# A change to a kernel

A Trainium2 kernel in raw Bass. Each change is traced through the code before it is run; then its result is given, and at the end why.

## The kernel

This version passes the check below. Parts that the changes do not touch are left out, as marked.

~~~python
from contextlib import ExitStack
import concourse.bass as bass
from concourse import mybir
F32 = mybir.dt.float32
F32R = mybir.dt.float32r
I32 = mybir.dt.int32
ALU = mybir.AluOpType
ACT = mybir.ActivationFunctionType
AX = mybir.AxisListType
P = 128
B, S, D = 8, 256, 256
N = B * S
TT = N // P
QT = S // P
KC = D // P
# ... lines 16 to 21 left out
E, F = 8, 1024
# ... lines 23 to 31 left out
def wait(eng, sem, value):
    if isinstance(value, int) and value <= 0:
        return
    eng.wait_ge(sem, value)
def wait_apart(eng, sem, value, passed):
    eng.wait_ge(sem, value)
    eng.sem_inc(passed, 1)
def semaphores(nc, ctx):
# ... lines 40 to 43 left out
    def sem(name):
        taken.append(nc.alloc_semaphore(name))
        return taken[-1]
    ctx.callback(clear)
    return sem
def split_matmul(pe, out, lhs, rhs, start, stop):
    pe.matmul(out, lhs[0], rhs[0], start=start, stop=False)
    pe.matmul(out, lhs[1], rhs[0], start=False, stop=False)
    return pe.matmul(out, lhs[0], rhs[1], start=False, stop=stop)
# ... lines 53 to 55 left out
def attention_phase(nc, layer, shared, dram):
    x, ident, tanh_g = shared["x"], shared["ident"], shared["tanh_g"]
    tg = tanh_g[:, layer:layer + 1]
    with ExitStack() as ctx:
        def sb(name, shape, dt=F32):
            return ctx.enter_context(nc.sbuf_tensor(f"{name}_a{layer}", shape, dt))
        def ps(name, shape):
            return ctx.enter_context(nc.psum_tensor(f"{name}_a{layer}", shape, F32))
        new_sem = semaphores(nc, ctx)
        def sem(name):
            return new_sem(f"{name}_a{layer}")
# ... lines 67 to 94 left out
        x_ld = [sem("x_ld0"), sem("x_ld1")]
        wq_ld, wk_ld, wv_ld, wo_ld = (sem(n) for n in ("wq_ld", "wk_ld", "wv_ld", "wo_ld"))
        ctx_ld = [sem(f"ctx_ld{i}") for i in range(2)]
        q_ld, k_ld = ([sem(f"{n}{i}") for i in range(3)] for n in ("q_ld", "k_ld"))
        w_hi, w_split, ctx_hi, ctx_split, xt_hi, ot_hi = (
            sem(n) for n in ("w_hi", "w_split", "ctx_hi", "ctx_split", "xt_hi", "ot_hi"))
        m_ld = sem("m_ld")
        pool_const, tgbo_ready = sem("pool_const"), sem("tgbo_ready")
        ln_stats, ln_mean, ln_eps, ln_rstd, xn_ready, bias_added = (
            sem(n) for n in ("ln_stats", "ln_mean", "ln_eps", "ln_rstd", "xn_ready", "bias_added"))
        xt_ps, xt_ready, q_ps, q_evac, k_ps, k_evac, q_round, k_round = (
            sem(n) for n in ("xt_ps", "xt_ready", "q_ps", "q_evac", "k_ps", "k_evac", "q_round", "k_round"))
        v_ps, v_done, s_ps, max_done, mt_ps, mt_ready = (
            sem(n) for n in ("v_ps", "v_done", "s_ps", "max_done", "mt_ps", "mt_ready"))
        st_ps, prob_ready, pv_ps, head_out, turned, sum_inv, o_ready = (
            sem(n) for n in ("st_ps", "prob_ready", "pv_ps", "head_out", "turned", "sum_inv", "o_ready"))
        ot_ps, ot_ready, out_ps, x_done = (sem(n) for n in ("ot_ps", "ot_ready", "out_ps", "x_done"))
        gate_ld, r_stat, r_mean, r_eps, r_rstd_ready, xr_ready, xr_stored, x_stored = (
            sem(n) for n in ("gate_ld", "r_stat", "r_mean", "r_eps", "r_rstd_ready", "xr_ready", "xr_stored", "x_stored"))
        rt_ps, rt_ready, lg_ps, lg_done = (sem(n) for n in ("rt_ps", "rt_ready", "lg_ps", "lg_done"))
# ... lines 115 to 188 left out
        def _(pool):
            def normalise_rows(b):
                pool.wait_ge(ln_mean, b * QT + QT)
                pool.tensor_scalar(var_eps[:, :], mean_var[:, :, 1], EPS, None, ALU.add).then_inc(ln_eps, 1)
# ... lines 193 to 196 left out
                for q in range(QT):
                    pool.tensor_scalar(xn[:, q, :], x[:, b * QT + q, :], mean_var[:, q, 0:1], rstd[:, q:q + 1],
                                       ALU.subtract, ALU.mult).then_inc(xn_ready, 1)
            def add_bias(b):
                pool.wait_ge(xn_ready, b * QT + QT)
                pool.wait_ge(tgbo_ready, 1)
                pool.tensor_tensor(x_tiles(b), x_tiles(b), spread(tgbo[:, :], 1, QT), ALU.add).then_inc(bias_added, 1)
            def router_rows(b):
                pool.wait_ge(r_mean, b * QT + QT)
                pool.tensor_scalar(r_var_eps[:, :], r_mean_var[:, :, 1], EPS, None, ALU.add).then_inc(r_eps, 1)
# ... lines 207 to 209 left out
                for q in range(QT):
                    t = b * QT + q
                    pool.tensor_scalar(xr[:, t, :], x[:, t, :], r_mean_var[:, q, 0:1], r_rstd[:, q:q + 1],
                                       ALU.subtract, ALU.mult).then_inc(xr_ready, 1)
# ... lines 214 to 331 left out
        def _(dve):
# ... lines 333 to 342 left out
            def values(b):
# ... lines 344 to 348 left out
                dve.tensor_tensor(v[b % 3][:, :, :, 0:HD], ps_lin[:, :].rearrange("p (k h d) -> p k h d", k=QT, d=HD),
                                  spread(bv[:, :].rearrange("p (h d) -> p h d", d=HD), 1, QT), ALU.add).then_inc(v_done, 1)
# ... lines 351 to 359 left out
            def normalise(b, u):
# ... lines 361 to 367 left out
                dve.tensor_tensor(o[:, :, u * P:(u + 1) * P].rearrange("p q (h d) -> p q h d", d=HD),
                                  turned_heads[:, :, :, 0:HD], spread(rsum[:, :, :], 3, HD), ALU.mult).then_inc(o_ready, 1)
            def residual(b):
                dve.wait_ge(out_ps, b + 1)
                dve.wait_ge(bias_added, b + 1)
                dve.scalar_tensor_tensor(x_tiles(b), ps_lin[:, :].rearrange("p (q d) -> p q d", q=QT), tg, x_tiles(b),
                                         ALU.mult, ALU.add).then_inc(x_done, 1)
# ... lines 375 to 383 left out
            def router_logits(b):
# ... lines 385 to 389 left out
                if layer:
                    dve.tensor_tensor(logits[:, tiles, :], lg, spread(gate_b[:, :], 1, QT), ALU.add).then_inc(lg_done, 1)
                else:
                    dve.tensor_copy(logits[:, tiles, :], lg).then_inc(lg_done, 1)
            def weights_first():
# ... lines 395 to 398 left out
                dve.tensor_scalar(tgbo[:, :], bo[:, :], tg, None, ALU.mult).then_inc(tgbo_ready, 1)
# ... lines 400 to 443 left out
        def _(pe):
            def turn(src, bank):
                for q in range(QT):
                    for k in range(KC):
                        ins = pe.transpose(bank[:, k * S + q * P:k * S + (q + 1) * P], src[:, q, k * P:(k + 1) * P], ident[:, :])
# ... lines 449 to 471 left out
            def heads_project(w, src, done):
                for c in range(KC):
                    for k in range(KC):
                        ins = split_matmul(pe, ps_lin[:, c * S:(c + 1) * S], [part[:, k, c * P:(c + 1) * P] for part in w],
                                           [part[:, k, :] for part in src], k == 0, k == KC - 1)
                ins.then_inc(done, 1)
            def token_major(src, w, done):
                for q in range(QT):
                    for k in range(KC):
                        ins = split_matmul(pe, ps_lin[:, q * D:(q + 1) * D], [part[:, k, q * P:(q + 1) * P] for part in src],
# ... lines 482 to 516 left out
            def max_transpose(b):
                pe.wait_ge(max_done, b * H + H)
                bank = ps_max[0][:, :, :].rearrange("p q s -> p (q s)")
                for q in range(QT):
                    ins = pe.transpose(bank[:, q * P:(q + 1) * P], mx[:, q, :], ident[:, :])
# ... lines 522 to 647 left out
def constants_phase(nc, shared, dram):
    with ExitStack() as ctx:
        gates = ctx.enter_context(nc.sbuf_tensor("gates_sb", [P, 4], F32))
        sem = semaphores(nc, ctx)
        odd = ctx.enter_context(nc.sbuf_tensor("odd", [P, 1], I32))
        g_ld, zeroed, ident_ready, tanh_done, odd_ready = (
            sem(n) for n in ("g_ld", "zeroed", "ident_ready", "tanh_done", "odd_ready"))
# ... lines 655 to 659 left out
        def _(dve):
# ... lines 661 to 664 left out
            dve.tensor_scalar(shared["odd_head"][:, 0:1], odd[:, :], -1.0, 1.0, ALU.mult, ALU.add).then_inc(odd_ready, 1)
# ... lines 666 to 668 left out
        def _(act):
            act.wait_ge(g_ld, 16)
            act.activation(shared["tanh_g"][:, :], gates[:, :], ACT.Tanh).then_inc(tanh_done, 1)
# ... lines 672 to 688 left out
def expert_buffers(nc, ctx, layer):
    sem = semaphores(nc, ctx)
    def sb(name, shape, dt=F32):
        return ctx.enter_context(nc.sbuf_tensor(f"{name}_w{layer}", shape, dt))
    def pair(name, shape):
        return [sb(f"{name}{i}", shape) for i in range(2)]
    buffers = {"w1_raw": pair("w1_raw", [P, KC * F + (0 if layer else FC)]),
               "w2_raw": pair("w2_raw", [P, FC * D + (0 if layer else D)]),
               "w1_ld": [sem(f"w1_ld{i}_w{layer}") for i in range(2)], "w2_ld": [sem(f"w2_ld{i}_w{layer}") for i in range(2)]}
    buffers["comb"] = sb("comb", [P, TT, E])
    if layer:
        buffers["out_added"] = sem("out_added_w1")
# ... lines 701 to 707 left out
def route_phase(nc, layer, shared, dram, buffers):
    x, ident = shared["x"], shared["ident"]
    tg = shared["tanh_g"][:, 2 + layer:3 + layer]
    with ExitStack() as ctx:
        def sb(name, shape, dt=F32):
            return ctx.enter_context(nc.sbuf_tensor(f"{name}_r{layer}", shape, dt))
        def ps(name, shape):
            return ctx.enter_context(nc.psum_tensor(f"{name}_r{layer}", shape, F32))
        new_sem = semaphores(nc, ctx)
        def sem(name):
            return new_sem(f"{name}_r{layer}")
# ... lines 719 to 729 left out
        earlier, first, end = sb("earlier", [P, E, E]), sb("first", [P, E]), sb("end", [P, E])
# ... lines 731 to 743 left out
        const = sem("const")
        comb_ready, comb_stored, noop_scaled = (sem(n) for n in ("comb_ready", "comb_stored", "noop_scaled"))
        step, exp_in, exp_done, chosen_ready, rank_ps, slots_ready, stored, tables_ready, token_ps, blocks_ready = (
            sem(n) for n in ("step", "exp_in", "exp_done", "chosen_ready", "rank_ps", "slots_ready", "stored", "tables_ready",
# ... lines 748 to 758 left out
        def _(pool):
# ... lines 760 to 763 left out
            else:
                out_dst = dram["out"][0:N, :].rearrange("(t p) d -> p t d", p=P)
                for c in range(TT // CT):
                    tiles = slice(c * CT, c * CT + CT)
                    pool.wait_ge(noop_scaled, c * CT + CT)
                    pool.dma_start(out_dst[:, tiles, :], xn[:, tiles, :], accum_op=ALU.add).then_inc(buffers["out_added"], 16)
# ... lines 770 to 799 left out
        def _(dve):
# ... lines 801 to 805 left out
            dve.tensor_scalar(token_no[:, :], shared["token_no"][:, :], float(-N), None, ALU.add).then_inc(const, 1)
            dve.tensor_scalar(parity[:, :], shared["lane_no"][:, 0:HALVES], 1, None, ALU.bitwise_and).then_inc(const, 1)
            dve.wait_ge(const, 7)
            dve.tensor_scalar(dummy[:, :], parity[:, :], float(P), row_no[:, 0:1], ALU.mult, ALU.add).then_inc(const, 1)
            dve.tensor_scalar(exp_rank[:, :], exp_no[:, :], -1.0, float(E), ALU.mult, ALU.add).then_inc(const, 1)
# ... lines 811 to 813 left out
            if layer:
# ... lines 815 to 818 left out
                dve.tensor_reduce(diff[:, :], expo[:, :, :], AX.X, ALU.add).then_inc(step, 1)
# ... lines 820 to 822 left out
                dve.tensor_tensor(scaled[:, :, :], expo[:, :, :], spread(ratio[:, :], 2, E), ALU.mult).then_inc(step, 1)
# ... lines 824 to 826 left out
            for i in range(2):
                src = score2 if i else score
                if i:
                    dve.scalar_tensor_tensor(score2[:, :, :], one_hot[0][:, :, :], -3e38, score[:, :, :], ALU.mult,
                                             ALU.add).then_inc(step, 1)
# ... lines 832 to 837 left out
                dve.tensor_tensor(valid[:, :, :], tmp[:, :, :], spread(exp_rank[:, :], 1, TT), ALU.mult).then_inc(step, 1)
# ... lines 839 to 848 left out
            if layer == 1:
                for i in range(2):
                    dve.tensor_scalar(col[i][:, :], top[i][:, :], 0.0, None, ALU.is_gt).then_inc(step, 1)
                    dve.wait_ge(step, n + 2 * i + 1)
                    dve.tensor_tensor(one_hot[i][:, :, :], one_hot[i][:, :, :], spread(col[i][:, :], 2, E),
                                      ALU.mult).then_inc(step, 1)
                    dve.wait_ge(step, n + 2 * i + 2)
                n += 4
            dve.tensor_tensor(chosen[:, :, :], one_hot[0][:, :, :], one_hot[1][:, :, :], ALU.add).then_inc(chosen_ready, 1)
            if layer == 0:
                dve.tensor_tensor(diff[:, :], top[1][:, :], top[0][:, :], ALU.subtract).then_inc(exp_in, 1)
                dve.wait_ge(exp_done, 1)
                dve.tensor_scalar(den[:, :], ratio[:, :], 1.0, None, ALU.add).then_inc(step, 1)
# ... lines 862 to 864 left out
                dve.tensor_tensor(wt[1][:, :], ratio[:, :], wt[0][:, :], ALU.mult).then_inc(step, 1)
# ... lines 866 to 868 left out
            for i in range(2):
                dve.tensor_scalar(weight[i][:, :], weights[i][:, :], tg, None, ALU.mult).then_inc(step, 1)
            n += 2
            dve.wait_ge(step, n)
            dve.tensor_tensor(tmp[:, :, :], one_hot[0][:, :, :], spread(weight[0][:, :], 2, E), ALU.mult).then_inc(step, 1)
            dve.tensor_tensor(valid[:, :, :], one_hot[1][:, :, :], spread(weight[1][:, :], 2, E), ALU.mult).then_inc(step, 1)
            dve.wait_ge(step, n + 2)
            dve.tensor_tensor(buffers["comb"][:, :, :], tmp[:, :, :], valid[:, :, :], ALU.add).then_inc(comb_ready, 1)
# ... lines 877 to 879 left out
            if layer == 0:
                dve.tensor_scalar(count[:, :], ps_cnt[:, :], float(SB - 1), None, ALU.add).then_inc(step, 1)
# ... lines 882 to 887 left out
                dve.tensor_tensor(earlier[:, :, :], earlier[:, :, :], spread(blocks_f[:, :], 1, E), ALU.mult).then_inc(step, 1)
                dve.wait_ge(step, n + 4)
                dve.tensor_reduce(first[:, :], earlier[:, :, :], AX.X, ALU.add).then_inc(step, 1)
                dve.wait_ge(step, n + 5)
                dve.tensor_scalar(base[:, :], first[:, :], float(SB), float(-SLOTS), ALU.mult, ALU.add).then_inc(step, 1)
                dve.tensor_tensor(end[:, :], first[:, :], blocks_f[:, :], ALU.add).then_inc(step, 1)
                dve.wait_ge(step, n + 7)
                n += 7
                dve.tensor_tensor(place[:, :, :], ps_rank[:, :, :], spread(base[:, :], 1, TT), ALU.add).then_inc(step, 1)
# ... lines 897 to 899 left out
                dve.tensor_reduce(blk_expert[:, :], past[:, :, :], AX.X, ALU.add).then_inc(step, 1)
                dve.wait_ge(step, n + 3)
                dve.tensor_scalar(blk_row[:, :], blk_expert[:, :], float(E - 1), float(P), ALU.min, ALU.mult).then_inc(step, 1)
                dve.wait_ge(step, n + 4)
                dve.tensor_scalar(shared["block_row"][:, :], blk_row[:, :], row_no[:, 0:1], None, ALU.add).then_inc(blocks_ready, 1)
                n += 4
            else:
                dve.tensor_scalar(base[:, :], exp_no[:, :], float(SB), float(-SLOTS), ALU.mult, ALU.add).then_inc(step, 1)
                dve.tensor_scalar(valid[:, :, :], ps_rank[:, :, :], float(SB), None, ALU.is_lt).then_inc(step, 1)
                dve.tensor_scalar(first[:, :], exp_no[:, :], float(E - 1), None, ALU.is_lt).then_inc(step, 1)
                dve.wait_ge(step, n + 3)
                dve.tensor_tensor(tmp[:, :, :], ps_rank[:, :, :], spread(base[:, :], 1, TT), ALU.add).then_inc(step, 1)
                dve.tensor_tensor(valid[:, :, :], valid[:, :, :], spread(first[:, :], 1, TT), ALU.mult).then_inc(step, 1)
                dve.wait_ge(step, n + 5)
                dve.tensor_tensor(place[:, :, :], tmp[:, :, :], valid[:, :, :], ALU.mult).then_inc(step, 1)
                n += 6
            dve.wait_ge(step, n)
            for i in range(2):
                dve.tensor_tensor(tmp[:, :, :], one_hot[i][:, :, :], place[:, :, :], ALU.mult).then_inc(step, 1)
                dve.wait_ge(step, n + 3 * i + 1)
                dve.tensor_reduce(col[i][:, :], tmp[:, :, :], AX.X, ALU.add).then_inc(step, 1)
                dve.wait_ge(step, n + 3 * i + 2)
                dve.tensor_scalar(slot[i][:, :], col[i][:, :], float(SLOTS), None, ALU.add).then_inc(slots_ready, 1)
                if i == 0:
                    dve.sem_inc(step, 1)
            n += 5
            dve.wait_ge(slots_ready, 2)
            for i in range(2):
                dve.tensor_scalar(quotient[:, i, :], slot[i][:, :], P.bit_length() - 1, None,
                                  ALU.arith_shift_right).then_inc(step, 1)
                dve.tensor_scalar(remainder[:, i, :], slot[i][:, :], P - 1, None,
                                  ALU.bitwise_and).then_inc(step, 1)
            dve.wait_ge(step, n + 4)
            dve.tensor_copy(half_of[:, :, :], quotient[:, :, :]).then_inc(step, 1)
            dve.tensor_copy(lane_of[:, :, :], remainder[:, :, :]).then_inc(step, 1)
            dve.wait_ge(step, n + 6)
            n += 6
            for i in range(2):
                if i:
                    dve.wait_ge(tables_ready, i)
                dve.tensor_tensor(is_half[:, :, :], spread(half_no[:, :], 1, TT), spread(half_of[:, i, :], 2, HALVES),
                                  ALU.is_equal).then_inc(step, 1)
                dve.tensor_tensor(is_lane[i][:, :, :], spread(lane_no[:, :], 1, TT), spread(lane_of[:, i, :], 2, P),
                                  ALU.is_equal).then_inc(step, 1)
                dve.wait_ge(step, n + 2)
                n += 2
                dve.tensor_tensor(token_at[i][:, :, :], is_half[:, :, :], spread(token_no[:, :], 2, HALVES),
                                  ALU.mult).then_inc(tables_ready, 1)
            if layer == 0:
                dve.tensor_tensor(buffers["block_is"][:, :, :], spread(exp_no[:, :], 1, L0_BLOCKS), spread(blk_expert[:, :], 2, E),
                                  ALU.is_equal).then_inc(step, 1)
                n += 1
            dve.wait_ge(step, n)
            dve.wait_ge(token_ps, 1)
            dve.scalar_tensor_tensor(unused[:, :], ps_token[:, :], 0.0, dummy[:, :], ALU.is_equal, ALU.mult).then_inc(step, 1)
            dve.wait_ge(step, n + 1)
            dve.scalar_tensor_tensor(shared["token_of"][:, :], unused[:, :], float(N), ps_token[:, :], ALU.add,
                                     ALU.add).then_inc(step, 1)
            dve.wait_ge(step, n + 2)
def expert_phase(nc, layer, shared, dram, buffers):
    ident = shared["ident"]
    blocks = E - 1 if layer else L0_BLOCKS
    RB = 4
    W = D + E
    with ExitStack() as ctx:
        def sb(name, shape, dt=F32):
            return ctx.enter_context(nc.sbuf_tensor(f"{name}_e{layer}", shape, dt))
        def ps(name, shape):
            return ctx.enter_context(nc.psum_tensor(f"{name}_e{layer}", shape, F32))
        new_sem = semaphores(nc, ctx)
        def sem(name):
            return new_sem(f"{name}_e{layer}")
        w1_raw, w2_raw, w1_ld, w2_ld = (buffers[n] for n in ("w1_raw", "w2_raw", "w1_ld", "w2_ld"))
        w1 = [[sb(f"w1_{i}{j}", [P, KC, FC, P], F32R) for j in range(2)] for i in range(2)]
        w2 = [[sb(f"w2_{i}{j}", [P, FC, D], F32R) for j in range(2)] for i in range(2)]
        b1 = [sb(f"b1_{i}", [P, FC]) for i in range(2)]
        b2 = [sb(f"b2_{i}", [P, D]) for i in range(2)]
        xe = [sb(f"xe{i}", [P, QT, W]) for i in range(2)]
        xe_t = [[sb(f"xe_t{i}{j}", [P, KC, SB], F32R) for j in range(2)] for i in range(2)]
        hid = [sb(f"hid{i}", [P, 2, SB]) for i in range(2)]
        h = [[sb(f"h{i}{j}", [P, FC, SB], F32R) for j in range(2)] for i in range(2)]
        y = [sb(f"y{i}", [P, QT, D]) for i in range(2)]
        slot_weight = sb("slot_weight", [P, blocks, QT])
# ... lines 983 to 989 stand in the diff
        xe_ld, y_out = ([sem(f"{n}{i}") for i in range(2)] for n in ("xe_ld", "y_out"))
# ... lines 991 to 996 stand in the diff
        block = ctx.enter_context(nc.Block())
        @block.sync
        def _(sp):
            if layer:
                def load_weights(b):
                    if b + 2 < blocks:
                        sp.wait_ge(w1_ready, b + 1)
                        sp.dma_start(w1_raw[b % 2][:, :], dram["w1"][(b + 2) * P:(b + 3) * P, :]).then_inc(w1_ld[b % 2], 16)
                    if b + 1 < blocks:
                        wait(sp, w2_ready, b)
                        sp.dma_start(w2_raw[(b + 1) % 2][:, :],
                                     dram["w2"][(b + 1) * P:(b + 2) * P, :]).then_inc(w2_ld[(b + 1) % 2], 16)
                for b in range(blocks):
                    load_weights(b)
            for b in (blocks - 2, blocks - 1):
                sp.wait_ge(y_out[b % 2], loaded(b, QT))
        @block.gpsimd
        def _(pool):
            def load_x(b):
                if b >= blocks:
                    return
                wait(pool, xe_ready, b - 1)
                for q in range(QT):
                    t = b * QT + q
                    pool.indirect_dma_start(
                        out=xe[b % 2][:, q, :], out_offset=None, in_=dram["xw"],
                        in_offset=bass.IndirectOffsetOnAxis(ap=shared["token_of"][:, t:t + 1], axis=0)).then_inc(xe_ld[b % 2], 16)
            def load_w1(b):
                if b < blocks:
                    pool.wait_ge(w1_ready, b - 1)
                    gather_weights(pool, "w1", buffers, shared, dram, b)
            def load_w2(b):
                if b < blocks:
# ... lines 1030 to 1042 stand in the diff
            load_x(0)
            load_x(1)
            if layer:
                load_x(2)
                for b in range(blocks):
                    load_x(b + 3)
                    add_to_tokens(b)
            else:
                for b in range(blocks):
                    load_w1(b + 2)
                    load_w2(b + 1)
                    load_x(b + 2)
                    if b >= 2:
                        add_to_tokens(b - 2)
                add_to_tokens(blocks - 2)
                add_to_tokens(blocks - 1)
        @block.scalar
        def _(act):
            def w1_high(b, k):
                if k == 0:
                    act.wait_ge(w1_ld[b % 2], loaded(b))
                    wait(act, h_ps, (b - 1) * NP)
                act.activation(w1[b % 2][0][:, k, :, :], w1_raw[b % 2][:, k * F:(k + 1) * F].rearrange("p (j f) -> p j f", j=FC),
                               ACT.Copy).then_inc(w1_hi, 1)
            def w2_high(b, k):
                if k == 0:
                    act.wait_ge(w2_ld[b % 2], loaded(b))
                    wait(act, y_ps, b - 1)
                js = slice(k * FC // 2, (k + 1) * FC // 2)
                act.activation(w2[b % 2][0][:, js, :], w2_raw[b % 2][:, 0:FC * D].rearrange("p (j d) -> p j d", d=D)[:, js, :],
                               ACT.Copy).then_inc(w2_hi, 1)
            def hidden(b, jp):
                act.wait_ge(h_ps, b * NP + jp + 1)
                wait(act, h_ready, b * NP + jp - 1)
                if layer:
                    act.activation(hid[jp % 2][:, :, :], ps_h[jp % RB][:, :, :], ACT.Relu).then_inc(hid_ready, 1)
                else:
                    for j in range(2):
                        ins = act.activation(hid[jp % 2][:, j, :], ps_h[jp % RB][:, j, :], ACT.Gelu,
# ... lines 1082 to 1107 stand in the diff
                    hidden(b, jp)
            if layer == 0:
                weigh(blocks - 2)
                weigh(blocks - 1)
        @block.vector
        def _(dve):
            def w1_low(b, k):
                dve.wait_ge(w1_hi, b * KC + k + 1)
                ins = dve.tensor_tensor(w1[b % 2][1][:, k, :, :],
                                        w1_raw[b % 2][:, k * F:(k + 1) * F].rearrange("p (j f) -> p j f", j=FC),
                                        w1[b % 2][0][:, k, :, :].bitcast(F32), ALU.subtract)
                if k == KC - 1:
                    if layer == 0:
                        ins = dve.tensor_copy(b1[b % 2][:, :], w1_raw[b % 2][:, KC * F:KC * F + FC])
                    ins.then_inc(w1_ready, 1)
            def w2_low(b, k):
                dve.wait_ge(w2_hi, b * 2 + k + 1)
                js = slice(k * FC // 2, (k + 1) * FC // 2)
                ins = dve.tensor_tensor(w2[b % 2][1][:, js, :],
                                        w2_raw[b % 2][:, 0:FC * D].rearrange("p (j d) -> p j d", d=D)[:, js, :],
                                        w2[b % 2][0][:, js, :].bitcast(F32), ALU.subtract)
                if k == 1:
                    if layer == 0:
                        ins = dve.tensor_copy(b2[b % 2][:, :], w2_raw[b % 2][:, FC * D:FC * D + D])
                    ins.then_inc(w2_ready, 1)
            def hidden_parts(b, jp):
                js = slice(2 * jp, 2 * jp + 2)
                dve.wait_ge(hid_ready, b * NP + jp + 1)
                wait(dve, y_ps, b - 1)
                dve.tensor_copy(h[b % 2][0][:, js, :], hid[jp % 2][:, :, :]).then_inc(h_hi, 1)
                dve.wait_ge(h_hi, b * NP + jp + 1)
# ... lines 1139 to 1144 stand in the diff
                        dve.wait_ge(y_out[b % 2], loaded(b - 2, QT))
                    for q in range(QT):
                        ins = dve.tensor_scalar(y[b % 2][:, q, :], ps_y[b % 2][:, q, :], slot_weight[:, b, q:q + 1], None, ALU.mult)
                    ins.then_inc(y_ready, 1)
                else:
# ... lines 1150 to 1155 stand in the diff
                    dve.tensor_copy(slot_weight[:, b, :], xe[b % 2][:, :, D + b])
                else:
                    dve.tensor_tensor(by_expert[:, :, :], xe[b % 2][:, :, D:D + E], spread(buffers["block_is"][:, b, :], 1, QT),
                                      ALU.mult).then_inc(picked, 1)
                    dve.wait_ge(picked, b + 1)
# ... lines 1161 to 1177 stand in the diff
                    output(b - 1)
            output(blocks - 1)
        @block.tensor
        def _(pe):
            def turn(b):
                pe.wait_ge(xe_ld[b % 2], loaded(b, QT))
                wait(pe, xe_ready, b - 1)
                for q in range(QT):
                    rows = xe[b % 2][:, q, 0:D].rearrange("p (d k) -> p k d", k=KC)
                    for k in range(KC):
                        ins = pe.transpose(ps_x[b % 2][:, k, q * P:(q + 1) * P], rows[:, k, :], ident[:, :])
                ins.then_inc(xe_ps, 1)
            def first_product(b):
                pe.wait_ge(xe_ready, b + 1)
                pe.wait_ge(w1_ready, b + 1)
                for jp in range(NP):
                    wait(pe, hid_ready, b * NP + jp + 1 - RB)
                    for j in range(2):
                        for k in range(KC):
# ... lines 1197 to 1213 stand in the diff
                first_product(b)
                second_product(b - 1)
            second_product(blocks - 1)
def program(nc, dram):
    with ExitStack() as ctx:
        def sb(name, shape, dt=F32):
            return ctx.enter_context(nc.sbuf_tensor(name, shape, dt))
        shared = {
            "x": sb("x_sb", [P, TT, D]),
            "xr": sb("xr", [P, TT, D]),
            "logits": sb("logits", [P, TT, E]),
            "ident": sb("ident", [P, P]),
            "zeros": sb("zeros", [P, D]),
            "ones": sb("ones", [P, P], BF16),
            "before": sb("before", [P, P], BF16),
            "expert_no": sb("expert_no", [P, E], I32),
            "block_no": sb("block_no", [P, L0_BLOCKS], I32),
            "lane_no": sb("lane_no_i", [P, P], I32),
            "token_no": sb("token_no_i", [P, TT], I32),
            "token_of": sb("token_of", [P, HALVES], I32),
            "row_no": sb("row_no_i", [P, 1], I32),
            "tanh_g": sb("tanh_g", [P, 4]),
            "odd_head": sb("odd_head", [P, 2]),
            "block_row": sb("block_row", [P, L0_BLOCKS], I32),
        }
        constants_phase(nc, shared, dram)
        for layer in range(2):
            mine = {**dram, **{k[3:]: v for k, v in dram.items() if k.startswith(f"L{layer}_")}}
            attention_phase(nc, layer, shared, mine)
            with ExitStack() as experts:
                buffers = expert_buffers(nc, experts, layer)
                route_phase(nc, layer, shared, mine, buffers)
                expert_phase(nc, layer, shared, mine, buffers)
def kernel(**inputs):
    import numpy as np
    import concourse.bacc as bacc
    from concourse import mybir as mb
    from concourse.bass_utils import run_bass_kernel_spmd
    nc = bacc.Bacc("TRN2", target_bir_lowering=False, num_devices=1)
    def rows(a):
        return np.broadcast_to(a.reshape(1, -1), (P, a.size))
    def by_slot(a):
        return a.reshape(-1, 2, 2, HG, HD).transpose(0, 2, 1, 3, 4).reshape(-1, D)
    a = {"x": inputs["x"].reshape(N, D), "ctx_t": inputs["ctx_1024"].reshape(N, D).T,
         "gates": rows(np.concatenate([inputs["g_xattn"], inputs["g_ffn"]]))}
    for l in ("L0", "L1"):
        for n in "qkvo":
            a[f"{l}_w{n}"] = inputs[f"{l}_xattn_W{n}"].T
        for n in "qk":
            a[f"{l}_w{n}"] = by_slot(a[f"{l}_w{n}"])
            a[f"{l}_b{n}"] = by_slot(inputs[f"{l}_xattn_b{n}"]).reshape(KC, P).T
        for n in "vo":
            a[f"{l}_b{n}"] = rows(inputs[f"{l}_xattn_b{n}"])
    b2 = np.broadcast_to(inputs["L0_ffn_b2"].reshape(E, 1, D), (E, P, D)).reshape(-1, D)
    def by_chunk(w1):
        return w1.reshape(-1, P, FC).transpose(0, 2, 1).reshape(-1, KC * F)
    a["L0_w1"] = np.concatenate([by_chunk(inputs["L0_ffn_W1"]), inputs["L0_ffn_b1"].reshape(-1, FC)], axis=1)
    a["L0_w2"] = np.concatenate([inputs["L0_ffn_W2"].reshape(-1, FC * D), b2], axis=1)
    a["L1_w1"] = by_chunk(inputs["L1_ffn_experts_inter"])
    a["L1_w2"] = inputs["L1_ffn_experts_out"].reshape(-1, FC * D)
    a["L0_gate_w"] = inputs["L0_ffn_gate_w"]
    a["L1_gate_w"] = inputs["L1_ffn_router_w"].T
    a["L1_gate_b"] = rows(inputs["L1_ffn_router_b"])
    arrays = {k: np.ascontiguousarray(v) for k, v in a.items()}
    dram = {k: nc.dram_tensor(k, v.shape, mb.dt.from_np(v.dtype), kind="ExternalInput").ap() for k, v in arrays.items()}
    dram["x1"] = nc.dram_tensor("x1", (N + QT * P, D), F32, kind="Internal").ap()
    dram["xw"] = nc.dram_tensor("normalised_weighted", (N + QT * P, D + E), F32, kind="Internal").ap()
    dram["out"] = nc.dram_tensor("out", (N + QT * P, D), F32, kind="ExternalOutput").ap()
    program(nc, dram)
    result = run_bass_kernel_spmd(nc, [arrays], core_ids=[0])
    return result.results[0]["out"][0:N].reshape(B, S, D)
~~~

## The check

Each version is built for the chip and then run in the instruction-level simulator with its race detector on. The run must end, and the outputs must be finite and agree with the reference within bounds. A version can fail by a data race, a semaphore race, a deadlock, NaN or inf, wrong values, a read of memory that it has not written, or a refusal by the build. The simulator fills memory that was never written with NaN and refuses most reads of bytes that still belong to an earlier tile.

## Change 1, to the kernel above

~~~diff
--- before.py
+++ after.py
@@ -983,7 +983,8 @@
         if layer == 0:
             y_raw = [sb(f"y_raw{i}", [P, QT, D]) for i in range(2)]
             by_expert = sb("by_expert", [P, QT, E])
-            picked, y_biased = sem("picked"), sem("y_biased")
+            unread = sb("unread", [P, 1])
+            picked, y_biased, last_biased = sem("picked"), sem("y_biased"), sem("last_biased")
         ps_x = [ps(f"ps_x{i}", [P, KC, SB]) for i in range(2)]
         ps_h = [ps(f"ps_h{i}", [P, 2, SB]) for i in range(RB)]
         ps_y = [ps(f"ps_y{i}", [P, QT, D]) for i in range(2)]
@@ -991,6 +992,7 @@
         w1_hi, w1_ready, w2_hi, w2_ready, xe_ps, xe_hi, xe_ready, h_ps, hid_ready, h_hi, h_ready, y_ps, y_ready = (
             sem(n) for n in ("w1_hi", "w1_ready", "w2_hi", "w2_ready", "xe_ps", "xe_hi", "xe_ready", "h_ps",
                              "hid_ready", "h_hi", "h_ready", "y_ps", "y_ready"))
+        last_ps, last_ready = sem("last_ps"), sem("last_ready")
         NP = FC // 2
         def loaded(b, dmas=1):
             return 16 * dmas * (b // 2 + 1)
@@ -1030,13 +1032,16 @@
                     wait(pool, w2_ready, b - 1)
                     gather_weights(pool, "w2", buffers, shared, dram, b)
             def add_to_tokens(b):
-                pool.wait_ge(y_ready, b + 1)
+                if b < blocks - 1:
+                    pool.wait_ge(y_ready, b + 1)
                 if b:
                     pool.wait_ge(y_out[(b - 1) % 2], loaded(b - 1, QT))
                 elif layer:
                     pool.wait_ge(buffers["out_added"], 16 * (TT // CT))
                 for q in range(QT):
                     t = b * QT + q
+                    if b == blocks - 1:
+                        pool.wait_ge(last_ready, q + 1)
                     pool.indirect_dma_start(
                         out=dram["out" if layer else "x1"], out_offset=bass.IndirectOffsetOnAxis(ap=shared["token_of"][:, t:t + 1], axis=0),
                         in_=y[b % 2][:, q, :], in_offset=None, compute_op=ALU.add).then_inc(y_out[b % 2], 16)
@@ -1082,26 +1087,35 @@
                                              bias=b1[b % 2][:, 2 * jp + j:2 * jp + j + 1])
                     ins.then_inc(hid_ready, 1)
             def weigh(b):
-                act.wait_ge(y_biased, b + 1)
+                if b < blocks - 1:
+                    act.wait_ge(y_biased, b + 1)
                 if b >= 2:
                     act.wait_ge(y_out[b % 2], loaded(b - 2, QT))
                 for q in range(QT):
+                    if b == blocks - 1:
+                        act.wait_ge(last_biased, q + 1)
                     ins = act.activation(y[b % 2][:, q, :], y_raw[b % 2][:, q, :], ACT.Copy, scale=slot_weight[:, b, q:q + 1])
-                ins.then_inc(y_ready, 1)
+                    if b == blocks - 1:
+                        ins.then_inc(last_ready, 1)
+                if b < blocks - 1:
+                    ins.then_inc(y_ready, 1)
             def inputs_high(b):
                 act.wait_ge(xe_ps, b + 1)
                 act.activation(xe_t[b % 2][0][:, :, :], ps_x[b % 2][:, :, :], ACT.Copy).then_inc(xe_hi, 1)
-            for k in range(KC):
-                w1_high(0, k)
+            for b in range(2):
+                for k in range(KC):
+                    w1_high(b, k)
+            if layer == 0:
+                act.activation(unread[:, :], shared["tanh_g"][:, 0:1], ACT.Gelu)
             inputs_high(0)
             for b in range(blocks):
                 for jp in range(NP):
                     if jp < KC:
-                        if b + 1 < blocks:
+                        if b and b + 1 < blocks:
                             w1_high(b + 1, jp)
                     else:
                         w2_high(b, jp - KC)
-                    if jp == NP - 1 and b + 1 < blocks:
+                    if jp == (NP - 1 if b else 1) and b + 1 < blocks:
                         inputs_high(b + 1)
                     if layer == 0 and jp == 0 and b >= 2:
                         weigh(b - 2)
@@ -1139,6 +1153,9 @@
                 dve.tensor_tensor(h[b % 2][1][:, js, :], hid[jp % 2][:, :, :], h[b % 2][0][:, js, :].bitcast(F32),
                                   ALU.subtract).then_inc(h_ready, 1)
             def output(b):
+                if b == blocks - 1:
+                    last_output(b)
+                    return
                 dve.wait_ge(y_ps, b + 1)
                 if layer:
                     if b >= 2:
@@ -1150,6 +1167,18 @@
                     wait(dve, y_ready, b - 1)
                     dve.tensor_tensor(y_raw[b % 2][:, :, :], ps_y[b % 2][:, :, :], spread(b2[b % 2][:, :], 1, QT),
                                       ALU.add).then_inc(y_biased, 1)
+            def last_output(b):
+                if layer:
+                    dve.wait_ge(y_out[b % 2], loaded(b - 2, QT))
+                else:
+                    dve.wait_ge(y_ready, b - 1)
+                for q in range(QT):
+                    dve.wait_ge(last_ps, q + 1)
+                    if layer:
+                        dve.tensor_scalar(y[b % 2][:, q, :], ps_y[(b + q) % 2][:, q, :], slot_weight[:, b, q:q + 1], None,
+                                          ALU.mult).then_inc(last_ready, 1)
+                    else:
+                        dve.tensor_tensor(y_raw[b % 2][:, q, :], ps_y[(b + q) % 2][:, q, :], b2[b % 2][:, :], ALU.add).then_inc(last_biased, 1)
             def inputs_low(b):
                 dve.wait_ge(xe_hi, b + 1)
                 if layer:
@@ -1161,17 +1190,18 @@
                     dve.tensor_reduce(slot_weight[:, b, :], by_expert[:, :, :], AX.X, ALU.add)
                 dve.tensor_tensor(xe_t[b % 2][1][:, :, :], ps_x[b % 2][:, :, :], xe_t[b % 2][0][:, :, :].bitcast(F32),
                                   ALU.subtract).then_inc(xe_ready, 1)
-            for k in range(KC):
-                w1_low(0, k)
+            for b in range(2):
+                for k in range(KC):
+                    w1_low(b, k)
             inputs_low(0)
             for b in range(blocks):
                 for jp in range(NP):
                     if jp < KC:
-                        if b + 1 < blocks:
+                        if b and b + 1 < blocks:
                             w1_low(b + 1, jp)
                     else:
                         w2_low(b, jp - KC)
-                    if jp == NP - 1 and b + 1 < blocks:
+                    if jp == (NP - 1 if b else 1) and b + 1 < blocks:
                         inputs_low(b + 1)
                     hidden_parts(b, jp)
                 if b:
@@ -1197,17 +1227,24 @@
                             ins = split_matmul(pe, ps_h[jp % RB][:, j, :], [w1[b % 2][s][:, k, 2 * jp + j, :] for s in range(2)],
                                                [xe_t[b % 2][s][:, k, :] for s in range(2)], k == 0, k == KC - 1)
                     ins.then_inc(h_ps, 1)
-                    if jp == NP - 2 and b + 1 < blocks:
+                    if jp == (NP - 2 if b else 0) and b + 1 < blocks:
                         turn(b + 1)
             def second_product(b):
                 pe.wait_ge(w2_ready, b + 1)
                 pe.wait_ge(h_ready, (b + 1) * NP)
                 wait(pe, y_ready if layer else y_biased, b - 1)
                 for q in range(QT):
+                    bank = ps_y[b % 2]
+                    if b == blocks - 1 and q:
+                        wait(pe, y_ready if layer else y_biased, b)
+                        bank = ps_y[(b + 1) % 2]
                     for j in range(FC):
-                        ins = split_matmul(pe, ps_y[b % 2][:, q, :], [h[b % 2][s][:, j, q * P:(q + 1) * P] for s in range(2)],
+                        ins = split_matmul(pe, bank[:, q, :], [h[b % 2][s][:, j, q * P:(q + 1) * P] for s in range(2)],
                                            [w2[b % 2][s][:, j, :] for s in range(2)], j == 0, j == FC - 1)
-                ins.then_inc(y_ps, 1)
+                    if b == blocks - 1:
+                        ins.then_inc(last_ps, 1)
+                if b < blocks - 1:
+                    ins.then_inc(y_ps, 1)
             turn(0)
             first_product(0)
             for b in range(1, blocks):
~~~

### Trace

1. The diff, hunk by hunk.
 - Allocation: layer 0 gains `unread` [P,1] and the semaphore `last_biased`.
 - Both layers gain the semaphores `last_ps` and `last_ready`.
 - `add_to_tokens`: the last block skips `y_ready` and waits `last_ready` >= q+1 before each scatter.
 - `weigh`: the last block waits `last_biased` per q and increments `last_ready` per q.
 - ACT prologue: `w1_high` for blocks 0 and 1, then a Gelu into `unread`; `inputs_high(1)` moves to b=0, jp=1.
 - `output`: the last block goes to `last_output`, which reads `ps_y[(b + q) % 2][:, q, :]`.
 - DVE prologue: `w1_low` for blocks 0 and 1; `inputs_low(1)` moves to b=0, jp=1.
 - PE: `turn(1)` moves to jp=0 of block 0; the last `second_product` puts q=1 in the other `ps_y` bank and increments `last_ps` per q.

2. Sizes. D=256 and QT=KC=2. The w1 rows hold KC*F = 2048 values viewed as FC chunks of P, so FC=8 and NP=4. With SB=256, each `ps_x`, `ps_h` and `ps_y` tile is 2 KiB: 2+4+2 = 8 banks, unchanged. The layer-0 SBUF total is near 198 KB against about 208 KiB, and `unread` adds a few bytes, so space is not at issue.

3. Early `w1_high(1, k)`. It waits `w1_ld[1]` >= loaded(1) = 16, and `wait(act, h_ps, 0)` returns at once. Could that load be issued only later in this phase, behind the stalled ACT? The in-phase loads start at block 2 (`load_w1(b + 2)`, `dram["w1"][(b + 2) * P:...`), so blocks 0 and 1 are loaded before and nothing here gates them; the issuing lines are left out. `w1[1]` has no earlier reader. In the main loop `if b and b + 1 < blocks` drops exactly the b=0 call, and b=1 calls `w1_high(2, ...)`, so each block is split once and `w1_hi` still reads b*KC+k+1.

4. Early `w1_low(1, k)`. DVE waits `w1_hi` >= 3 and 4; ACT issues those four activations before `inputs_high(0)`, so no cycle forms. `b1[1]` gets its first write here. `w1_ready` reaches 2 earlier, so `load_w1(3)` may refill `w1_raw[1]` earlier. Can its increment satisfy the `w1_ld[1]` >= 16 wait? No: `pool.wait_ge(w1_ready, b - 1)` with b=3 needs 2, which follows ACT's wait and both readers of `w1_raw[1]`. In layer 1 the sync queue waits `w1_ready, b + 1` with b=1, the same value 2.

5. The Gelu. It reads `tanh_g`, written in `constants_phase`, an earlier phase, and writes `unread`, which nobody reads. An [P,1] SBUF-to-SBUF ACTIVATE is legal, and the name is used only under `if layer == 0`. Its neighbours on ACT touch neither operand.

6. `turn(1)` at b=0, jp=0. PE order: turn(0), six small matmuls per j for jp=0, `h_ps`=1, then `xe_ld[1]` >= 32 and `wait(pe, xe_ready, 0)`, which returns. Pool issues `load_x(1)` with no wait. `ps_x[1]` is unused so far. Then `xe_ps`=2, and jp=1 proceeds. For b>=1 the condition gives NP-2 as before: turn(2) at jp=2 of block 1 waits `xe_ready` >= 1, which frees `ps_x[0]`.

7. The three-engine loop at b=0. ACT: hidden(0,0) needs `h_ps`=1; `inputs_high(1)` needs `xe_ps`=2, which PE gives right after. DVE: hidden_parts(0,0) needs `hid_ready`=1; `inputs_low(1)` needs `xe_hi`=2, issued by ACT before hidden(0,1). hidden(0,1) waits `h_ready` 0, and hidden(0,2) waits `h_ready` >= 1, already given. PE in block 0 has no positive `hid_ready` wait up to jp=3 (3+1-4=0). The chain runs forward. At b=1 the code returns to its earlier placement.

8. `by_expert` reuse is closer in time: does block 1's multiply overwrite it while block 0's `tensor_reduce`, which has no increment, still reads? The block-0 `xe_ready` instruction follows that reduce on DVE's strict FIFO (as the Trainium skill's tensor engine page states it). PE waits `xe_ready` 1, gives `h_ps` 1, ACT gives `hid_ready` 1, and DVE's `hidden_parts(0, 0)` waits for it before `inputs_low(1)`. The overwrite therefore comes behind a semaphore chain. The read after write keeps `dve.wait_ge(picked, b + 1)`. `ps_x[1]` is read by ACT, then by DVE after `xe_hi`=2, so the two do not share the bank at once.

9. Last block, PE. Take layer 1: blocks=7, b=6. For q=0 it waits `y_ready` >= 5, bank `ps_y[0]`, freed by output(4). For q=1 it waits `y_ready` >= 6, bank `ps_y[1]`. Is there a sixth increment? output(0..5) gives six, and output(5) runs in DVE iteration b=6 before `last_output`, needing `y_ps` >= 6 from second_product(5), already issued. Layer 0 uses `y_biased` the same way, with blocks-1 increments. The bank's previous reader is finished by that wait, as the Trainium skill's PSUM page asks in guarding by bank. The two accumulation groups now sit in different banks, so `start` at j=0 clears nothing live.

10. `last_output` reads `ps_y[(b + q) % 2][:, q, :]`: q=0 is `ps_y[0][:,0]`, q=1 is `ps_y[1][:,1]` at b=6, matching PE. The wait `last_ps` >= q+1 sits on each q's final matmul. While DVE reads q=0, PE writes the other bank. `y_ps` now ends at blocks-1; its largest waits are output(blocks-2) at blocks-1 and `wait(..., y_ps, b - 1)` at blocks-2, so none starves.

11. Buffer reuse in the last block. Layer 1: DVE waits `y_out[b % 2]` >= loaded(b-2) before writing `y`. Layer 0: DVE waits `y_ready` >= blocks-2, given by weigh(0..blocks-3), all done by ACT at jp=0 of the last iteration; that frees `y_raw[b % 2]`. ACT in weigh(blocks-1) keeps the `y_out` wait, reads `y_raw` q after `last_biased` >= q+1, and gives `last_ready`. No value is shared between incrementers: `last_ready` has ACT in layer 0 and DVE in layer 1.

12. Pool's last block keeps `y_out[(b - 1) % 2]` >= loaded(b-1), then waits `last_ready` 1 and 2, one scatter each. Can the first scatter's 16 falsely meet another wait on `y_out[b % 2]`? The loaded(b-2) waits by ACT or DVE stand before the first `last_ready`, and the sync queue's final wait needs both scatters' full count. The removed `y_ready, blocks` wait is replaced per q over the very bytes sent. Both scatters still target the tokens of a single block, as before.

13. Weighing. No fault was found on any traced schedule. The riskiest new access is PE's q=1 write into `ps_y[(b + 1) % 2]`, closed by `wait(pe, y_ready if layer else y_biased, b)`. Next is the earlier `by_expert` overwrite, closed by the `hid_ready` chain. The change is expected to pass; residual doubt lies in the left-out loads of blocks 0 and 1.

Verdict before the run: it passes the check (chance of passing: 88 in 100).

### Result

The version passed the check. It also gave the right result on a Trainium2 chip.

## Why change 1 passed

A near version failed with a data race:

~~~text
PsumBankConflict: PSUM bank conflict (core 0): DVE READ(ps_y0_e0) and the earlier PE WRITE(ps_y0_e0) both use PSUM bank 6, partitions 0-31, and nothing orders them: the earlier instruction is PE instruction #3771 and engine DVE is only synchronized with PE instructions through #3752.
Prior Instruction I-8056 :  PE Matmult out=[dt.float32@ps_y0_e0_set+256:[[512, 128], [1, 256]]] in=[dt.float32r@w2_00_e0_set+1536:[[2048, 128], [1, 256]], dt.float32r@h00_e0_set+1664:[[2048, 128], [1, 128]]] start_tensor_calc=False stop_tensor_calc=False tile_size=(128, 128) tile_position=(0, 0) 
[cut]
~~~

From that version to this one:

~~~diff
--- before.py
+++ after.py
@@ -1176,8 +1176,8 @@
                     dve.wait_ge(last_ps, q + 1)
                     if layer:
-                        dve.tensor_scalar(y[b % 2][:, q, :], ps_y[b % 2][:, q, :], slot_weight[:, b, q:q + 1], None,
+                        dve.tensor_scalar(y[b % 2][:, q, :], ps_y[(b + q) % 2][:, q, :], slot_weight[:, b, q:q + 1], None,
                                           ALU.mult).then_inc(last_ready, 1)
                     else:
-                        dve.tensor_tensor(y_raw[b % 2][:, q, :], ps_y[b % 2][:, q, :], b2[b % 2][:, :], ALU.add).then_inc(last_biased, 1)
+                        dve.tensor_tensor(y_raw[b % 2][:, q, :], ps_y[(b + q) % 2][:, q, :], b2[b % 2][:, :], ALU.add).then_inc(last_biased, 1)
             def inputs_low(b):
                 dve.wait_ge(xe_hi, b + 1)
@@ -1235,6 +1235,10 @@
                 wait(pe, y_ready if layer else y_biased, b - 1)
                 for q in range(QT):
+                    bank = ps_y[b % 2]
+                    if b == blocks - 1 and q:
+                        wait(pe, y_ready if layer else y_biased, b)
+                        bank = ps_y[(b + 1) % 2]
                     for j in range(FC):
-                        ins = split_matmul(pe, ps_y[b % 2][:, q, :], [h[b % 2][s][:, j, q * P:(q + 1) * P] for s in range(2)],
+                        ins = split_matmul(pe, bank[:, q, :], [h[b % 2][s][:, j, q * P:(q + 1) * P] for s in range(2)],
                                            [w2[b % 2][s][:, j, :] for s in range(2)], j == 0, j == FC - 1)
                     if b == blocks - 1:
~~~

The last block now hands its rows over one `q` at a time, so DVE reads `q=0` while PE still computes `q=1`. In the near version both halves lay in `ps_y[b % 2]`.

The message fits that. PE writes `ps_y0_e0_set+256`, the `q=1` half. Operand offsets 1536 and 1664 are j=6 and 6·256+128. DVE is synchronized only through #3752, and #3771 is 19 later: the first matmul of j=6, after 18 for j=0 to 5. So #3752 is the last of `q=0`, where `last_ps` rises. The DVE access is likely the layer-0 `tensor_tensor` of `last_output`. The columns differ but the bank is shared.

The deciding rule comes from both the message and the Trainium skill's PSUM page: two engines are kept apart by bank and quadrant, not by address.

Here `bank = ps_y[(b + 1) % 2]` moves `q=1` to the other bank, and DVE follows with `ps_y[(b + q) % 2]`. That bank was last read by the block before; `wait(pe, y_ready if layer else y_biased, b)` holds PE until that read is done. Leaving out this wait alone: not run. The original kernel was protected by a single `y_ps` increment after both halves.

The trace in hindsight. The forecast was right. Steps 9 and 10 decided it: they close the bank write with the `y_ready`/`y_biased` wait and match DVE's index to PE's; for layer 1, 5 and then 6 increments recount correctly. No step's conclusion is found false, but step 2 words one loosely: the FC chunks of P divide each F=1024 slice of the w1 row, not all 2048 values, which would give 16; FC=8 stands. Step 3 rested on left-out lines for the loads of blocks 0 and 1, and step 2's "near 198 KB" partly on sizes not printed. The pass settles the load doubt in the simulator, and the right result came on a chip too; the build settles the space.

To carry over. When a handover from PE to DVE is split so that one part is read while the next is computed, check that the parts lie in different PSUM banks, that reader and writer choose the same bank, and that a wait covers the borrowed bank's previous reader.
